# A change to a kernel

A Trainium2 kernel in raw Bass. Each change is traced through the code before it is run; then its result is given, and at the end why.

## The inputs

The reference program's inputs, by name, type and shape:

~~~text
x: float32 [32, 64, 128]
ctx_1024: float32 [32, 64, 128]
L0_attn_Wq: float32 [128, 128]
L0_attn_Wk: float32 [128, 128]
L0_attn_Wv: float32 [128, 128]
L0_attn_Wo: float32 [128, 128]
L0_attn_lq1: float32 [8]
L0_attn_lk1: float32 [8]
L0_attn_lq2: float32 [8]
L0_attn_lk2: float32 [8]
L0_attn_ln_g: float32 [16]
L0_attn_ln_b: float32 [16]
L0_xattn_wq_w: float32 [128, 128]
L0_xattn_wq_b: float32 [128]
L0_xattn_wk_w: float32 [128, 128]
L0_xattn_wk_b: float32 [128]
L0_xattn_wv_w: float32 [128, 128]
L0_xattn_wv_b: float32 [128]
L0_xattn_wo_w: float32 [128, 128]
L0_xattn_wo_b: float32 [128]
L0_ffn_gate_w: float32 [8, 128]
L0_ffn_expert_w: float32 [8, 128, 128]
L0_ffn_expert_b: float32 [8, 128]
L0_ffn_combine_w: float32 [128, 128]
L1_attn_in_proj_weight: float32 [3072, 128]
L1_attn_in_proj_bias: float32 [3072]
L1_attn_out_proj_weight: float32 [128, 1024]
L1_attn_out_proj_bias: float32 [128]
L1_xattn_W: float32 [128, 256]
L1_xattn_b: float32 [128]
L1_ffn_gamma: float32 [128]
L1_ffn_beta: float32 [128]
L1_ffn_router_w: float32 [8, 128]
L1_ffn_W1: float32 [8, 128, 512]
L1_ffn_W2: float32 [8, 512, 128]
~~~

## The kernel

This version passes the check below. Parts that the changes do not touch are left out, as marked.

~~~python
from contextlib import ExitStack
import numpy as np
import concourse.bass as bass
from concourse import mybir
F32 = mybir.dt.float32
BF16 = mybir.dt.bfloat16
U32 = mybir.dt.uint32
ACT = mybir.ActivationFunctionType
ALU = mybir.AluOpType
AX = mybir.AxisListType
P = 128
B, S, E = 32, 64, 128
NT = B * S // P
LN_EPS = 1e-5
CHUNK = 512
NPAIR, HD, VD = 8, 8, 16
H1, D1 = 16, 64
NJ = H1 // 2
NE = 8
FF = 512
NF = FF // P
LAM_INIT = 0.8 - 0.6 * float(np.exp(-0.3 * 12))
ROUTER_TEMP = 1.5
MASKED = -1e30
def ge(engine, semaphore, value):
    if not isinstance(value, int) or value > 0:
        engine.wait_ge(semaphore, value)
def upto(value, most):
    return min(value, most) if isinstance(value, int) else value
def pipelined(engine, parts, n=NT):
    most, least = max(lag for lag, _ in parts), min(lag for lag, _ in parts)
    def step(i, parity):
        for lag, part in parts:
            if not isinstance(i, int) or 0 <= i + lag < n:
                part(i + lag, (parity + lag) % 2)
    lo, hi = 2 - least, n - most
    hi -= (hi - lo) % 2
    for i in range(-most, lo):
        step(i, i % 2)
    with engine.Fori(lo, hi - 1, 2) as i:
        step(i, lo % 2)
        step(i + 1, (lo + 1) % 2)
    for i in range(hi, n - least):
        step(i, i % 2)
class Norm:
    def __init__(self, nc, ctx, tag):
        self.nc = nc
        sb = lambda name, shape: ctx.enter_context(nc.sbuf_tensor(f"{tag}_{name}", shape, F32))
        sem = lambda name: ctx.enter_context(nc.semaphore(f"{tag}_{name}"))
        self.y, self.out = sb("y", [P, P]), sb("normed", [P, P])
        self.stats, self.mv, self.rstd = sb("stats", [P, 6]), sb("mv", [P, 2]), sb("rstd", [P, 2])
        self.y_ready, self.stats_ready, self.mv_ready = sem("y_ready"), sem("stats_ready"), sem("mv_ready")
        self.rstd_ready, self.normed = sem("rstd_ready"), sem("normed_ready")
    def statistics(self, dve, t, src, residual):
        nc = self.nc
        ge(dve, self.normed, t)
        nc.vector.tensor_tensor(self.y[:], src, residual, ALU.add).then_inc(self.y_ready, 1)
        dve.wait_ge(self.y_ready, t + 1)
        self.moments(dve, t, self.y[:])
    def moments(self, dve, t, src):
        nc = self.nc
        nc.vector.bn_stats(self.stats[:], src).then_inc(self.stats_ready, 1)
        dve.wait_ge(self.stats_ready, t + 1)
        dve.nop(nofuse=True)
        nc.vector.bn_aggr(self.mv[:], self.stats[:]).then_inc(self.mv_ready, 1)
    def power(self, pool, t, neghalf, eps):
        nc = self.nc
        pool.wait_ge(self.mv_ready, t + 1)
        ge(pool, self.normed, t)
        nc.gpsimd.tensor_tensor(self.rstd[:, 0:1], self.mv[:, 1:2], eps, ALU.add).then_inc(self.rstd_ready, 1)
        pool.wait_ge(self.rstd_ready, 2 * t + 1)
        nc.gpsimd.tensor_tensor(self.rstd[:, 1:2], self.rstd[:, 0:1], neghalf, ALU.pow).then_inc(self.rstd_ready, 1)
    def scaling(self, dve, t, src=None, dst=None):
        dve.wait_ge(self.rstd_ready, 2 * t + 2)
        self.nc.vector.tensor_scalar(self.out[:] if dst is None else dst, self.y[:] if src is None else src, self.mv[:, 0:1],
                                     self.rstd[:, 1:2], ALU.subtract, ALU.mult).then_inc(self.normed, 1)
def pair_attention(nc, banks, self_diff, w, q_src, kv_src, km, vb, residual, res_next, xt_next, c, logits=None):
    tag = "self" if self_diff else "cross"
    with ExitStack() as ctx:
        def sb(name, shape, dt=F32):
            return ctx.enter_context(nc.sbuf_tensor(f"{tag}_{name}", shape, dt))
        def sem(name):
            return ctx.enter_context(nc.semaphore(f"{tag}_{name}"))
# ... lines 84 to 96 left out
        norm = Norm(nc, ctx, tag)
# ... lines 98 to 119 left out
        YLAG = -2 if self_diff else -1
        block = ctx.enter_context(nc.Block())
        @block.tensor
        def _(pe):
# ... lines 124 to 129 left out
            if self_diff:
                pe.wait_ge(lam_step, 5)
            def scores(t, p):
                ge(pe, vb_ready, 2 * t)
                pe.wait_ge(xdup_ready, t + 1)
# ... lines 135 to 143 left out
            def transposes(t, p):
                for u in range(2):
                    pe.wait_ge(prob_ready, 2 * t + u + 1)
                    ge(pe, probt_ready, 2 * (t - 1) + u + 1)
                    for j in range(4):
                        last = nc.tensor.transpose(ps_t[u][:, P * j:P * (j + 1)], prob[:, u, P * j:P * (j + 1)], c["ident"])
                    last.then_inc(transp_done, 1)
            def weighted(t, p):
                ge(pe, on_ready, 2 * t)
                for u in range(2):
                    pe.wait_ge(probt_ready, 2 * t + u + 1)
                    pe.wait_ge(vb_ready, 2 * t + u + 1)
                    for j in range(4):
                        last = nc.tensor.matmul(ps_o[:, 136 * u + 34 * j:136 * u + 34 * (j + 1)],
                                                probt[:, u, P * j:P * (j + 1)],
                                                vb[:, 2 * t + u, j].rearrange("p h d -> p (h d)"), start=True, stop=True)
                    last.then_inc(pv_done, 1)
            def combine(t, p):
                pe.wait_ge(on_ready, 2 * t + 2)
                if self_diff:
                    ge(pe, norm.y_ready, t - 1)
                    for u in range(2):
                        last = nc.tensor.matmul(ps_d[:, 0:P], comb[:, u, :], on[:, u].rearrange("p h d -> p (h d)"),
                                                start=u == 0, stop=u == 1)
                else:
                    ge(pe, norm.y_ready, t)
                    for u in range(2):
                        last = nc.tensor.matmul(ps_d[:, S * u:S * (u + 1)], on[:, u].rearrange("p h d -> p (h d)"),
                                                c["both"], start=True, stop=True)
                last.then_inc(comb_done, 1)
            def back(t, p):
                pe.wait_ge(norm.normed, t + 1)
                ge(pe, xt_ready, t)
                if self_diff:
                    pe.wait_ge(ot_ready, t + 1)
                else:
                    ge(pe, gate_out, t)
                nc.tensor.transpose(ps_a[:, 0:P], norm.out[:], c["ident"]).then_inc(back_done, 1)
            def heads_back(t, p):
                pe.wait_ge(hn_done, t + 1)
                ge(pe, ot_ready, t)
                ge(pe, xt_ready, t - 1)
                nc.tensor.transpose(ps_a[:, P:2 * P], hn_o[:].rearrange("p h d -> p (h d)"), c["ident"]).then_inc(hnt_done, 1)
            def project(t, p):
                pe.wait_ge(ot_ready, t + 1)
                if self_diff:
                    pe.wait_ge(hn_step, upto(3 * (t + 1) + 2, 3 * (NT - 1) + 2))
                nc.tensor.matmul(ps_d[:, P:2 * P], ot[:], w["o"], start=True, stop=True).then_inc(wo_done, 1)
            def gate(t, p):
                pe.wait_ge(xnt_ready, t + 1)
                pe.wait_ge(xt_ready, t + 1)
                nc.tensor.matmul(ps_a[:, 2 * P:2 * P + NE], xnt[:], w["gate"], start=True, stop=True).then_inc(gate_done, 1)
            if self_diff:
                pipelined(pe, [(1, scores), (-1, combine), (-3, back), (-2, heads_back), (0, transposes), (-2, project),
                               (0, weighted)])
            else:
                pipelined(pe, [(1, scores), (-1, combine), (-2, back), (0, transposes), (-1, project), (-2, gate),
                               (0, weighted)])
        @block.vector
        def _(dve):
            if self_diff:
# ... lines 205 to 212 left out
                for u in range(2):
                    nc.vector.scalar_tensor_tensor(comb[:, u, :], c["second"][:, u, :], lam[:, 4:5], c["first"][:, u, :],
                                                   ALU.mult, ALU.add).then_inc(lam_step, 1)
            def softmax(t, p):
                for u in range(2):
                    pe_tile = ps_s[u][:].rearrange("p (h k) -> p h k", h=NPAIR)
                    dve.wait_ge(scores_done, 2 * t + u + 1)
                    ge(dve, score_ready, 2 * (t - 1) + u + 1)
                    nc.vector.reduce_max(top[:, u, :], pe_tile, axis=AX.X).then_inc(top_ready, 1)
                    dve.wait_ge(top_ready, 2 * t + u + 1)
                    ge(dve, prob_ready, 2 * (t - 1) + u + 1)
                    nc.vector.tensor_tensor(score[:, u].rearrange("p (h k) -> p h k", h=NPAIR), pe_tile,
                                            top[:, u, :].unsqueeze(2).broadcast_to([P, NPAIR, S]),
                                            ALU.subtract).then_inc(score_ready, 1)
# ... lines 227 to 265 left out
            def head_scale(t, p):
                dve.wait_ge(hn_rstd, 2 * t + 2)
                ge(dve, hnt_done, t)
                nc.vector.tensor_tensor(hn_o[:], hn_c[:], hn_r[:, 1, :].unsqueeze(2).broadcast_to([P, NPAIR, VD]),
                                        ALU.mult).then_inc(hn_done, 1)
            def statistics(t, p):
                dve.wait_ge(wo_done, t + 1)
                norm.statistics(dve, t, ps_d[:, P:2 * P], residual(t))
            def scaling(t, p):
                ge(dve, back_done, t)
                ge(dve, res_ready, t)
                norm.scaling(dve, t)
            if self_diff:
                dve.wait_ge(ones_ready, 1)
                pipelined(dve, [(1, softmax), (-1, head_centre), (1, value_blocks), (-2, statistics), (-1, head_scale),
                                (0, over_sums), (-2, scaling)])
            else:
                pipelined(dve, [(1, softmax), (-1, statistics), (1, value_blocks), (0, over_sums), (-1, scaling)])
        @block.scalar
        def _(act):
            for n in range(8):
                act.wait_ge(proj_done, n + 1)
                dst = (kt if n < 4 else qt)[:, CHUNK * (n % 4):CHUNK * (n % 4 + 1)]
                bias = w["kb"] if n < 4 else w["qb"]
                if bias is None:
                    nc.scalar.activation(dst, ps_s[n % 2][:], ACT.Copy).then_inc(proj_out, 1)
                else:
                    nc.scalar.activation(dst, ps_s[n % 2][:], ACT.Identity, bias=bias).then_inc(proj_out, 1)
            if self_diff:
                act.wait_ge(lam_step, 2)
                nc.scalar.activation(lam[:, 2:4], lam[:, 0:2], ACT.Exp).then_inc(lam_exp, 1)
            def tokens_twice(t, p):
                ge(act, values_done, 2 * (t - 1))
                nc.scalar.activation(xdup[:, p], kv_src[:, bass.ds(P * t, P)].rearrange("p (u s) -> p u s", u=2).unsqueeze(2)
                                     .broadcast_to([P, 2, 2, S]), ACT.Copy).then_inc(xdup_ready, 1)
            def queries(t, p):
                ge(act, scores_done, 2 * (t - 1))
                for a in range(2):
                    nc.scalar.activation(q2[:, p, :, a, :], qt[:, bass.ds(P * t, P)].rearrange("p (u s) -> p u s", u=2),
                                         ACT.Copy, scale=c["parity"][:, a:a + 1]).then_inc(q2_ready, 1)
            def exponent(t, p):
                for u in range(2):
                    act.wait_ge(score_ready, 2 * t + u + 1)
                    ge(act, transp_done, 2 * (t - 1) + u + 1)
                    nc.scalar.activation(prob[:, u, :], score[:, u, :], ACT.Exp).then_inc(prob_ready, 1)
            def probs_t(t, p):
                for u in range(2):
                    act.wait_ge(transp_done, 2 * t + u + 1)
                    ge(act, pv_done, 2 * (t - 1) + u + 1)
                    nc.scalar.activation(probt[:, u, :], ps_t[u][:], ACT.Copy).then_inc(probt_ready, 1)
            def feature_major(t, p):
                act.wait_ge(back_done, t + 1)
                if self_diff:
                    act.wait_ge(hnt_done, upto(t + 2, NT))
                else:
                    ge(act, gate_done, t)
                    nc.scalar.activation(xnt[:], ps_a[:, 0:P], ACT.Copy).then_inc(xnt_ready, 1)
                nc.scalar.activation(xt_next[:, bass.ds(P * t, P)], ps_a[:, 0:P], ACT.Copy).then_inc(xt_ready, 1)
            def outputs_t(t, p):
                if self_diff:
                    act.wait_ge(hnt_done, t + 1)
                    ge(act, wo_done, t)
                    nc.scalar.activation(ot[:], ps_a[:, P:2 * P], ACT.Identity, bias=w["ob"], scale=w["og"]).then_inc(ot_ready, 1)
                else:
                    act.wait_ge(comb_done, t + 1)
                    ge(act, wo_done, t)
                    nc.scalar.activation(ot[:], ps_d[:, 0:P], ACT.Identity, bias=w["vb"]).then_inc(ot_ready, 1)
            def gate_logits(t, p):
                act.wait_ge(gate_done, t + 1)
                nc.scalar.activation(logits[:, t, :], ps_a[:, 2 * P:2 * P + NE], ACT.Copy).then_inc(gate_out, 1)
            if self_diff:
                pipelined(act, [(-3, feature_major), (-2, outputs_t), (0, probs_t), (1, exponent), (2, tokens_twice), (2, queries)])
            else:
                pipelined(act, [(-1, outputs_t), (-2, feature_major), (0, probs_t), (1, exponent), (2, tokens_twice), (2, queries), (-2, gate_logits)])
        @block.gpsimd
        def _(pool):
            pool.wait_ge(proj_out, 4)
            def keys(t, p):
                for u in range(2):
                    nc.gpsimd.tensor_tensor(km[:, 2 * t + u, :].rearrange("p (h k) -> p h k", h=NPAIR),
                                            kt[:, bass.ds(P * t + S * u, S)].unsqueeze(1).broadcast_to([P, NPAIR, S]),
                                            c["pair"].unsqueeze(2).broadcast_to([P, NPAIR, S]), ALU.mult).then_inc(km_ready, 1)
            def head_power(t, p):
                pool.wait_ge(hn_var, t + 1)
                ge(pool, hn_done, t)
                nc.gpsimd.tensor_tensor(hn_r[:, 0, :], hn_v[:], c["eps"], ALU.add).then_inc(hn_rstd, 1)
                pool.wait_ge(hn_rstd, 2 * t + 1)
                nc.gpsimd.tensor_tensor(hn_r[:, 1, :], hn_r[:, 0, :], c["neghalf"], ALU.pow).then_inc(hn_rstd, 1)
            def power(t, p):
                norm.power(pool, t, c["neghalf"][:, 0:1], c["eps"][:, 0:1])
            def keep_residual(t, p):
                pool.wait_ge(norm.normed, t + 1)
                if self_diff:
                    nc.gpsimd.tensor_tensor(res_next[:, t, :], norm.out[:], w["next_bias"], ALU.add).then_inc(res_ready, 1)
                else:
                    nc.gpsimd.tensor_copy(res_next[:, t, :], norm.out[:]).then_inc(res_ready, 1)
            if self_diff:
                pipelined(pool, [(-1, head_power), (-2, power), (3, keys), (-2, keep_residual)])
            else:
                pipelined(pool, [(-1, power), (3, keys), (-1, keep_residual)])
            pool.wait_ge(res_ready, NT)
def route(nc, ctx, tag, logits, iota, temp):
    sb = lambda name, shape, dt=F32: ctx.enter_context(nc.sbuf_tensor(f"{tag}_{name}", shape, dt))
    sem = lambda name: ctx.enter_context(nc.semaphore(f"{tag}_{name}"))
# ... lines 370 to 376 left out
    def before(dve):
        for t in range(NT):
            nc.vector.max(ranked[:, t, :], logits[:, t, :]).then_inc(step, 1)
        for t in range(NT):
            dve.wait_ge(step, t + 1)
            nc.vector.max_index(place[:, t, :], ranked[:, t, :], logits[:, t, :]).then_inc(step, 1)
        nc.vector.tensor_tensor(ex[:], ranked[:], ranked[:, :, 0:1].broadcast_to([P, NT, NE]), ALU.subtract).then_inc(ready, 1)
    def exponent(act):
        act.wait_ge(ready, 1)
        nc.scalar.activation(ex[:], ex[:], ACT.Exp, scale=1.0 / temp).then_inc(exped, 1)
    def after(dve):
# ... lines 388 to 404 left out
        dve.wait_ge(weights_ready, 1)
    return before, exponent, after, weight
def first_experts(nc, banks, w, xt, x_res, logits, xpos, c):
    with ExitStack() as ctx:
        def sb(name, shape, dt=F32):
            return ctx.enter_context(nc.sbuf_tensor(f"moe_{name}", shape, dt))
        def sem(name):
            return ctx.enter_context(nc.semaphore(f"moe_{name}"))
# ... lines 413 to 416 left out
        norm = Norm(nc, ctx, "moe")
        before, exponent, after, weight = route(nc, ctx, "moe_route", logits, c["iota"], 1.0)
        xs_ready, expert_done, silu_ready = sem("xs_ready"), sem("expert_done"), sem("silu_ready")
        mix_step, mt_done, mt_ready, comb_done = sem("mix_step"), sem("mt_done"), sem("mt_ready"), sem("comb_done")
# ... lines 421 to 425 left out
        def _(pe):
            def experts(t, p):
                pe.wait_ge(xs_ready, t + 1)
                for h in range(2):
                    ge(pe, silu_ready, 2 * (t - 2) + h + 1)
                    cols = slice(CHUNK * h, CHUNK * (h + 1))
                    nc.tensor.matmul(ps_e[2 * p + h][:], c["ones3"], w["eb3"][:, cols], start=True, stop=False)
                    nc.tensor.matmul(ps_e[2 * p + h][:], xs[:, p], w["expert"][:, cols], start=False, stop=True).then_inc(expert_done, 1)
            def mixed_t(t, p):
                pe.wait_ge(mix_step, NE * (t + 1))
                ge(pe, mt_ready, t)
                for k in range(2):
                    last = nc.tensor.matmul(ps_m[:, 0:P], mixed[:, p, k], c["ident"], start=k == 0, stop=k == 1)
                last.then_inc(mt_done, 1)
            def combine(t, p):
                pe.wait_ge(mt_ready, t + 1)
                ge(pe, norm.y_ready, t)
                nc.tensor.matmul(ps_y[:, 0:P], mixt[:], w["combine"], start=True, stop=True).then_inc(comb_done, 1)
            def back(t, p):
                pe.wait_ge(norm.normed, t + 1)
                ge(pe, xp_ready, t)
                nc.tensor.transpose(ps_b[:, 0:P], norm.out[:], c["ident"]).then_inc(back_done, 1)
            pipelined(pe, [(-1, combine), (-2, back), (1, experts), (0, mixed_t)])
        @block.scalar
        def _(act):
            exponent(act)
            def silu(t, p):
                for h in range(2):
                    act.wait_ge(expert_done, 2 * t + h + 1)
                    ge(act, mix_step, NE * (t - 2) + 4 * h + 4)
                    nc.scalar.activation(act_out[:, p, 4 * h:4 * h + 4, :], ps_e[2 * p + h][:].rearrange("p (e d) -> p e d", e=4),
                                         ACT.Silu).then_inc(silu_ready, 1)
            def mixed_t(t, p):
                act.wait_ge(mt_done, t + 1)
                ge(act, comb_done, t)
                nc.scalar.activation(mixt[:], ps_m[:, 0:P], ACT.Copy).then_inc(mt_ready, 1)
            def positions(t, p):
                act.wait_ge(back_done, t + 1)
                nc.scalar.activation(xpos_v[:, bass.ds(2 * t, 2), :], ps_b[:, 0:P].rearrange("f (s p) -> f s p", s=2),
                                     ACT.Copy).then_inc(xp_ready, 1)
            pipelined(act, [(-1, mixed_t), (-2, positions), (1, silu)])
        @block.vector
        def _(dve):
            before(dve)
            after(dve)
            def mix(t, p):
                for e in range(NE):
                    if e % 4 == 0:
                        dve.wait_ge(silu_ready, 2 * t + e // 4 + 1)
                    if e == 0:
                        ge(dve, mt_done, t - 1)
                    if e < 2:
                        ins = nc.vector.tensor_scalar(mixed[:, p, e], act_out[:, p, e, :], weight[:, t, e:e + 1], None, ALU.mult)
                    else:
                        dve.wait_ge(mix_step, NE * t + e - 1)
                        ins = nc.vector.scalar_tensor_tensor(mixed[:, p, e % 2], act_out[:, p, e, :], weight[:, t, e:e + 1],
                                                             mixed[:, p, e % 2],
                                                             ALU.mult, ALU.add)
                    ins.then_inc(mix_step, 1)
            def statistics(t, p):
                dve.wait_ge(comb_done, t + 1)
                norm.statistics(dve, t, ps_y[:, 0:P], x_res[:, t, :])
            def scaling(t, p):
                ge(dve, back_done, t)
                norm.scaling(dve, t)
            pipelined(dve, [(-1, statistics), (0, mix), (-1, scaling)])
        @block.gpsimd
        def _(pool):
            def tokens(t, p):
                ge(pool, expert_done, 2 * (t - 1))
                nc.gpsimd.tensor_copy(xs[:, p], xt[:, bass.ds(P * t, P)]).then_inc(xs_ready, 1)
            def power(t, p):
                norm.power(pool, t, c["neghalf"][:, 0:1], c["eps"][:, 0:1])
            pipelined(pool, [(-1, power), (2, tokens)])
def sequence_attention(nc, banks, w, xpos, ct, res, res_next, xt_next, c):
    with ExitStack() as ctx:
        def sb(name, shape, dt=F32):
            return ctx.enter_context(nc.sbuf_tensor(f"seq_{name}", shape, dt))
        def sem(name):
            return ctx.enter_context(nc.semaphore(f"seq_{name}"))
        xg = sb("xg", [P, 2, 2, P])
        q2 = sb("q2", [P, 2, NJ, 4, 2, B])
        kg = sb("kg", [P, 2, NJ, P])
        vg = sb("vg", [P, 2, 2, 4, P])
        qb = sb("qb", [P, 2, NJ, 4])
        score = sb("score", [P, 2, NJ, 2, B])
        prob = sb("prob", [P, 2, NJ, S])
        probn = sb("probn", [P, 2, NJ, S])
        probt = sb("probt", [P, 2, 4, P])
        top, total, rsum = sb("top", [P, 2, NJ]), sb("total", [P, 2, NJ]), sb("rsum", [P, 2, NJ])
        ot = sb("ot", [P, 2, 4, 2, 2, 2, B])
        csum, context = sb("csum", [P, 4, B]), sb("context", [P, P])
        norm = Norm(nc, ctx, "seq")
        ps_p, ps_s, ps_t, ps_o, ps_y = banks[0:2], banks[2:4], banks[4], banks[5:7], banks[7]
        xg_ready, q_done, k_done, v_done = sem("xg_ready"), sem("q_done"), sem("k_done"), sem("v_done")
# ... lines 521 to 523 left out
        transp_done, probt_ready, pv_done, ot_ready = sem("transp_done"), sem("probt_ready"), sem("pv_done"), sem("ot_ready")
        wo_done, rest_done, rest_ready = sem("wo_done"), sem("rest_done"), sem("rest_ready")
        back_done, xt_ready, res_ready = sem("back_done"), sem("xt_ready"), sem("res_ready")
        context_done = sem("context_done")
        block = ctx.enter_context(nc.Block())
        @block.tensor
        def _(pe):
            def queries(n):
                def part(t, p):
                    pe.wait_ge(xg_ready, 2 * t + 1)
                    ge(pe, v_out, 2 * t - 1 + n)
                    for j in range(4):
                        col = P * (4 * n + j)
                        last = nc.tensor.matmul(ps_p[n][:, P * j:P * (j + 1)], w["in"][:, col:col + P], xg[:, p, 0, :],
                                                start=True, stop=True)
                    last.then_inc(q_done, 1)
                return part
            def keys(n):
                def part(t, p):
                    pe.wait_ge(q_out, 4 * t + 2 + 2 * n)
                    for j in range(4):
                        col = P * (NJ + 4 * n + j)
                        last = nc.tensor.matmul(ps_p[n][:, P * j:P * (j + 1)], w["in"][:, col:col + P], xg[:, p, 0, :],
                                                start=True, stop=True)
                    last.then_inc(k_done, 1)
                return part
            def values(n):
                def part(t, p):
                    pe.wait_ge(xg_ready, 2 * t + 2)
                    pe.wait_ge(k_out, 8 * t + 4 + 4 * n)
                    nc.tensor.matmul(ps_p[n][:], xg[:, p, n, :],
                                     w["in"][:, 2 * H1 * D1:].rearrange("p (j a d) -> p a j d", a=2, d=P)[:, n],
                                     start=True, stop=True).then_inc(v_done, 1)
                return part
            def scores(t, p):
                pe.wait_ge(q_out, 4 * t + 4)
                pe.wait_ge(k_out, 8 * t + 8)
# ... lines 561 to 569 left out
            def transposes(n):
                def part(t, p):
                    pe.wait_ge(probn_ready, 2 * t + n + 1)
                    ge(pe, probt_ready, 2 * t + n)
                    if n == 0:
                        ge(pe, xt_ready, t - 2)
                    for j in range(4):
                        last = nc.tensor.transpose(ps_t[:, P * j:P * (j + 1)],
                                                   probn[:, n, 2 * j:2 * j + 2].rearrange("p a k -> p (a k)"), c["ident"])
                    last.then_inc(transp_done, 1)
                return part
            def weighted(n):
                def part(t, p):
                    pe.wait_ge(probt_ready, 2 * t + n + 1)
                    pe.wait_ge(v_out, 2 * t + 2)
                    ge(pe, ot_ready, 8 * t + 4 * n)
                    for jj in range(4):
                        for s in range(2):
                            rows = slice(64 * s, 64 * (s + 1))
                            last = nc.tensor.matmul(ps_o[s][:, P * jj:P * (jj + 1)], vg[rows, p, s ^ n, jj, :], probt[rows, n, jj, :],
                                                    start=True, stop=True)
                    last.then_inc(pv_done, 1)
                return part
            def project(t, p):
                pe.wait_ge(ot_ready, 8 * t + 8)
                pe.wait_ge(rest_ready, upto(t + 4, NT))
                ge(pe, norm.y_ready, t)
                for j in range(NJ):
                    last = nc.tensor.matmul(ps_y[:, 0:P], ot[:, p, j // 2, j % 2].rearrange("p n b s -> p (n b s)"), w["out"][:, j, :],
                                            start=j == 0, stop=j == NJ - 1)
                last.then_inc(wo_done, 1)
            def residual_t(t, p):
                pe.wait_ge(xg_ready, 2 * t + 1)
                ge(pe, rest_ready, t)
                ge(pe, norm.y_ready, t - 3)
                nc.tensor.transpose(ps_y[:, P:2 * P], xg[:, p, 0, :], c["ident"]).then_inc(rest_done, 1)
            def back(t, p):
                pe.wait_ge(norm.normed, t + 1)
                pe.wait_ge(probt_ready, upto(2 * (t + 3), 2 * NT))
                ge(pe, xt_ready, t)
                nc.tensor.transpose(ps_t[:, 0:P], norm.out[:], c["ident"]).then_inc(back_done, 1)
            pe.wait_ge(setup, 5)
            nc.tensor.matmul(ps_s[0][:, 0:P], csum[:].rearrange("f r b -> f (r b)"), w["x_w2"], start=True, stop=True
                             ).then_inc(context_done, 1)
            pe.wait_ge(setup, 6)
            pipelined(pe, [(1, scores), (2, queries(0)), (2, queries(1)), (0, transposes(0)), (2, keys(0)), (0, transposes(1)),
                           (2, keys(1)), (0, weighted(0)), (2, values(0)), (2, values(1)), (2, residual_t), (0, weighted(1)),
                           (-1, project), (-2, back)])
        @block.vector
        def _(dve):
            nc.vector.memset(score[:], MASKED).then_inc(setup, 1)
            for a in range(2):
                nc.vector.tensor_scalar(qb[:, a], w["in_b"][:, 0:NJ].unsqueeze(2).broadcast_to([P, NJ, 4]), c["h2"][:, a:a + 1],
                                        None, ALU.mult).then_inc(setup, 1)
            nc.vector.reduce_sum(csum[:, 0, :], ct.rearrange("f (b s) -> f b s", b=B), axis=AX.X).then_inc(setup, 1)
            dve.wait_ge(setup, 4)
            nc.vector.tensor_copy(csum[:, 1:4, :], csum[:, 0:1, :].broadcast_to([P, 3, B])).then_inc(setup, 1)
            dve.wait_ge(context_done, 1)
            nc.vector.scalar_tensor_tensor(context[:], ps_s[0][:, 0:P], 1.0 / S, w["x_b"], ALU.mult, ALU.add).then_inc(setup, 1)
            dve.wait_ge(setup, 6)
            def residual(t, p):
                dve.wait_ge(rest_done, t + 1)
                nc.vector.tensor_tensor(res[:, t, :], ps_y[:, P:2 * P], w["out_b"], ALU.add).then_inc(rest_ready, 1)
            def queries(n):
                def part(t, p):
                    dve.wait_ge(q_done, 2 * t + n + 1)
                    ge(dve, scores_done, 2 * (t - 1))
                    for a in range(2):
                        bias = qb[:, a, 4 * n:4 * n + 4].rearrange("p j b -> p (j b)").unsqueeze(2).broadcast_to([P, 16, B])
                        nc.vector.scalar_tensor_tensor(q2[:, p, 4 * n:4 * n + 4, :, a, :].rearrange("p j b s -> p (j b) s"),
                                                       ps_p[n][:].rearrange("p (j s) -> p j s", s=B), c["h2"][:, a:a + 1], bias,
                                                       ALU.mult, ALU.add).then_inc(q_out, 1)
                return part
            def values(n):
                def part(t, p):
                    dve.wait_ge(v_done, 2 * t + n + 1)
                    ge(dve, pv_done, 2 * (t - 1))
                    nc.vector.tensor_tensor(vg[:, p, n], ps_p[n][:].rearrange("p (j d) -> p j d", j=4),
                                            w["v_b"].rearrange("p (j a d) -> p a j d", a=2, d=P)[:, n], ALU.add).then_inc(v_out, 1)
                return part
            def softmax(t, p):
                for n in range(2):
                    dve.wait_ge(scores_done, 2 * t + n + 1)
                    ge(dve, prob_ready, 2 * (t - 1) + n + 1)
                    for b in range(2):
                        rows = slice(64 * b, 64 * (b + 1))
                        src = ps_s[n][rows].rearrange("p (j b s) -> p j b s", j=NJ, b=2)[:, :, b, :]
                        ge(dve, score_ready, 4 * (t - 1) + 2 * n + b + 1)
                        nc.vector.reduce_max(top[rows, n, :], src, axis=AX.X).then_inc(top_ready, 1)
                    for b in range(2):
                        rows = slice(64 * b, 64 * (b + 1))
                        src = ps_s[n][rows].rearrange("p (j b s) -> p j b s", j=NJ, b=2)[:, :, b, :]
                        dve.wait_ge(top_ready, 4 * t + 2 * n + b + 1)
                        nc.vector.tensor_tensor(score[rows, n, :, b, :], src, top[rows, n, :].unsqueeze(2).broadcast_to([64, NJ, B]),
                                                ALU.subtract).then_inc(score_ready, 1)
            def sums(t, p):
                for n in range(2):
                    dve.wait_ge(prob_ready, 2 * t + n + 1)
                    ge(dve, probn_ready, 2 * (t - 1) + n + 1)
                    nc.vector.reduce_sum(total[:, n, :], prob[:, n], axis=AX.X).then_inc(total_ready, 1)
                    dve.wait_ge(total_ready, 2 * t + n + 1)
                    nc.vector.reciprocal(rsum[:, n, :], total[:, n, :]).then_inc(rsum_ready, 1)
            def statistics(t, p):
                dve.wait_ge(wo_done, t + 1)
                norm.statistics(dve, t, ps_y[:, 0:P], res[:, t, :])
            def scaling(t, p):
                ge(dve, back_done, t)
                ge(dve, res_ready, t)
                norm.scaling(dve, t)
            pipelined(dve, [(1, softmax), (2, queries(0)), (2, queries(1)), (1, sums), (2, values(0)), (2, values(1)),
                            (2, residual), (-1, statistics), (-1, scaling)])
        @block.scalar
        def _(act):
            def exponent(t, p):
                for n in range(2):
                    act.wait_ge(score_ready, 4 * t + 2 * n + 2)
                    ge(act, probn_ready, 2 * (t - 1) + n + 1)
                    nc.scalar.activation(prob[:, n], score[:, n].rearrange("p j b s -> p j (b s)"), ACT.Exp).then_inc(prob_ready, 1)
            def keys(n):
                def part(t, p):
                    act.wait_ge(k_done, 2 * t + n + 1)
                    ge(act, scores_done, 2 * (t - 1))
                    for j in range(4 * n, 4 * n + 4):
                        nc.scalar.activation(kg[:, p, j, :], ps_p[n][:, P * (j % 4):P * (j % 4 + 1)], ACT.Identity,
                                             bias=w["in_b"][:, NJ + j:NJ + j + 1]).then_inc(k_out, 1)
                return part
            def probs_t(n):
                def part(t, p):
                    act.wait_ge(transp_done, 2 * t + n + 1)
                    ge(act, pv_done, 2 * (t - 1) + n + 1)
                    nc.scalar.activation(probt[:, n], ps_t[:].rearrange("p (j q) -> p j q", j=4), ACT.Copy).then_inc(probt_ready, 1)
                return part
            def outputs_t(n):
                def part(t, p):
                    act.wait_ge(pv_done, 2 * t + n + 1)
                    ge(act, wo_done, t - 1)
                    for s in range(2):
                        for a in range(2):
                            rows = slice(64 * a, 64 * (a + 1))
                            src = ps_o[s][rows].rearrange("p (j b a s) -> p j b a s", j=4, b=2, a=2)[:, :, :, a, :]
                            nc.scalar.activation(ot[rows, p, :, s ^ n, n], src, ACT.Copy).then_inc(ot_ready, 1)
                return part
            def feature_major(t, p):
                act.wait_ge(back_done, t + 1)
                nc.scalar.activation(xt_next[:, bass.ds(P * t, P)], ps_t[:, 0:P], ACT.Copy).then_inc(xt_ready, 1)
            pipelined(act, [(0, probs_t(0)), (2, keys(0)), (0, probs_t(1)), (1, exponent), (2, keys(1)), (0, outputs_t(0)),
                            (0, outputs_t(1)), (-2, feature_major)])
        @block.gpsimd
        def _(pool):
            def tokens(t, p):
                ge(pool, v_done, 2 * (t - 1))
                ge(pool, rest_done, t - 1)
                nc.gpsimd.tensor_copy(xg[:, p, 0, :], xpos[:, bass.ds(P * t, P)]).then_inc(xg_ready, 1)
                nc.gpsimd.tensor_copy(xg[:, p, 1, 0:S], xpos[:, bass.ds(P * t + S, S)])
                nc.gpsimd.tensor_copy(xg[:, p, 1, S:P], xpos[:, bass.ds(P * t, S)]).then_inc(xg_ready, 1)
            def normalise(t, p):
                for n in range(2):
                    pool.wait_ge(rsum_ready, 2 * t + n + 1)
                    ge(pool, transp_done, 2 * (t - 1) + n + 1)
                    nc.gpsimd.tensor_tensor(probn[:, n], prob[:, n], rsum[:, n, :].unsqueeze(2).broadcast_to([P, NJ, S]),
                                            ALU.mult).then_inc(probn_ready, 1)
            def power(t, p):
                norm.power(pool, t, c["neghalf"][:, 0:1], c["eps"][:, 0:1])
            def keep_residual(t, p):
                pool.wait_ge(norm.normed, t + 1)
                nc.gpsimd.tensor_tensor(res_next[:, t, :], norm.out[:], context[:], ALU.add).then_inc(res_ready, 1)
            pool.wait_ge(setup, 6)
            pipelined(pool, [(1, normalise), (3, tokens), (-1, power), (-1, keep_residual)])
            pool.wait_ge(res_ready, NT)
def position_linear(nc, banks, w, xt, x_res, logits, xn_next, res_next, c):
    with ExitStack() as ctx:
        def sb(name, shape, dt=F32):
            return ctx.enter_context(nc.sbuf_tensor(f"lin_{name}", shape, dt))
        def sem(name):
            return ctx.enter_context(nc.semaphore(f"lin_{name}"))
# ... lines 745 to 751 left out
        def _(pe):
            def linear(t, p):
                pe.wait_ge(xs_ready, t + 1)
                ge(pe, outer.y_ready, t)
                nc.tensor.matmul(ps_y[:, 0:P], xs[:], w["x_w1"], start=True, stop=True).then_inc(lin_done, 1)
            def back(t, p):
                pe.wait_ge(inner.normed, t + 1)
                ge(pe, xn_ready, t)
                nc.tensor.transpose(ps_b[:, 0:P], inner.out[:], c["ident"]).then_inc(back_done, 1)
            def gate(t, p):
                pe.wait_ge(xnt_ready, t + 1)
                ge(pe, gate_out, t)
                nc.tensor.matmul(ps_g[:, 0:NE], xnt[:], w["router"], start=True, stop=True).then_inc(gate_done, 1)
            pipelined(pe, [(1, linear), (-1, back), (-2, gate)])
        @block.vector
        def _(dve):
            def statistics(t, p):
                dve.wait_ge(lin_done, t + 1)
                outer.statistics(dve, t, ps_y[:, 0:P], x_res[:, t, :])
            def inner_scaling(t, p):
                ge(dve, back_done, t)
                inner.scaling(dve, t, outer.out[:])
            def scaling(t, p):
                ge(dve, inner.normed, t)
                ge(dve, kept, t)
                outer.scaling(dve, t)
            def inner_statistics(t, p):
                dve.wait_ge(outer.normed, t + 1)
                inner.moments(dve, t, outer.out[:])
            pipelined(dve, [(0, statistics), (-1, inner_scaling), (0, scaling), (0, inner_statistics)])
        @block.scalar
        def _(act):
            def feature_major(t, p):
                act.wait_ge(back_done, t + 1)
                ge(act, gate_done, t)
                nc.scalar.activation(xnt[:], ps_b[:, 0:P], ACT.Identity, bias=w["beta"], scale=w["gamma"]).then_inc(xnt_ready, 1)
                nc.scalar.activation(xn_next[:, bass.ds(P * t, P)], ps_b[:, 0:P], ACT.Identity, bias=w["beta"],
                                     scale=w["gamma"]).then_inc(xn_ready, 1)
            def gate_logits(t, p):
                act.wait_ge(gate_done, t + 1)
                nc.scalar.activation(logits[:, t, :], ps_g[:, 0:NE], ACT.Copy).then_inc(gate_out, 1)
            pipelined(act, [(-1, feature_major), (-2, gate_logits)])
        @block.gpsimd
        def _(pool):
            def tokens(t, p):
                ge(pool, lin_done, t)
                nc.gpsimd.tensor_copy(xs[:], xt[:, bass.ds(P * t, P)]).then_inc(xs_ready, 1)
            def powers(t, p):
                outer.power(pool, t, c["neghalf"][:, 0:1], c["eps"][:, 0:1])
                inner.power(pool, t, c["neghalf"][:, 0:1], c["eps"][:, 0:1])
            def keep(t, p):
                nc.gpsimd.tensor_tensor(res_next[:, t, :], outer.out[:], outer.out[:], ALU.add).then_inc(kept, 1)
            pipelined(pool, [(0, powers), (0, keep), (2, tokens)])
            pool.wait_ge(kept, NT)
def last_experts(nc, banks, w1_dram, w2_dram, xn, acc, logits, out_dram, c):
    with ExitStack() as ctx:
        def sb(name, shape, dt=F32):
            return ctx.enter_context(nc.sbuf_tensor(f"ffn_{name}", shape, dt))
        def sem(name):
            return ctx.enter_context(nc.semaphore(f"ffn_{name}"))
# ... lines 812 to 815 left out
        norm = Norm(nc, ctx, "ffn")
        before, exponent, after, weight = route(nc, ctx, "ffn_route", logits, c["iota"], ROUTER_TEMP)
        w_in = [sem(f"w_in{k}") for k in range(2)]
        hid_done, silu_ready, out_done, acc_ready, out_sent = sem("hid_done"), sem("silu_ready"), sem("out_done"), sem("acc_ready"), sem("out_sent")
        ps_h, ps_z = banks[0:2], banks[2:4]
        CH = B * S // CHUNK
        block = ctx.enter_context(nc.Block())
        def experts(engine, pair):
            pair(0)
            with engine.Fori(1, NE // 2 - 1) as i:
                pair(i)
            pair(NE // 2 - 1)
        @block.sync
        def _(sp):
            for e in range(NE):
                ge(sp, out_done, CH * (e - 1))
                ge(sp, w_in[e % 2], 32 * (e // 2))
                sp.dma_start(w1[:, e % 2, :], w1_dram[e]).then_inc(w_in[e % 2], 16)
                sp.dma_start(w2[:, e % 2], w2_dram[e].rearrange("(f p) d -> p f d", p=P)).then_inc(w_in[e % 2], 16)
            for t in range(NT):
                sp.wait_ge(norm.normed, t + 1)
                sp.dma_start(out_dram[:, 4 * t:4 * t + 4, :].rearrange("s p d -> p s d"), yout[:, t, :]).then_inc(out_sent, 16)
            sp.wait_ge(out_sent, 16 * NT)
        @block.tensor
        def _(pe):
            def hidden(i, k, ch):
                q = 2 * CH * i + CH * k + ch
                pe.wait_ge(w_in[k], 32 * (i + 1))
                for f in range(NF):
                    ge(pe, silu_ready, NF * q + f - 1)
                    nc.tensor.matmul(ps_h[f % 2][:], w1[:, k, P * f:P * (f + 1)], xn[:, CHUNK * ch:CHUNK * (ch + 1)],
                                     start=True, stop=True).then_inc(hid_done, 1)
            def output(i, k, ch):
                q = 2 * CH * i + CH * k + ch
                pe.wait_ge(silu_ready, NF * (q + 1))
                ge(pe, acc_ready, q - 1)
                for tt in range(4):
                    for f in range(NF):
                        last = nc.tensor.matmul(ps_z[q_parity(ch)][:, P * tt:P * (tt + 1)], ht[:, q_parity(ch), f, P * tt:P * (tt + 1)],
                                                w2[:, k, f, :], start=f == 0, stop=f == NF - 1)
                last.then_inc(out_done, 1)
            def pair(i):
                for u in range(2 * CH):
                    if u < 2 * CH - 1:
                        hidden(i, (u + 1) // CH, (u + 1) % CH)
                    elif not isinstance(i, int) or i < NE // 2 - 1:
                        hidden(i + 1, 0, 0)
                    output(i, u // CH, u % CH)
            hidden(0, 0, 0)
            experts(pe, pair)
        @block.scalar
        def _(act):
            exponent(act)
            def pair(i):
                for u in range(2 * CH):
                    q = 2 * CH * i + u
                    ge(act, out_done, q - 1)
                    for f in range(NF):
                        act.wait_ge(hid_done, NF * q + f + 1)
                        nc.scalar.activation(ht[:, u % 2, f, :], ps_h[f % 2][:], ACT.Silu).then_inc(silu_ready, 1)
            experts(act, pair)
        @block.vector
        def _(dve):
            before(dve)
            after(dve)
            def pair(i):
                for u in range(2 * CH):
                    q = 2 * CH * i + u
                    dve.wait_ge(out_done, q + 1)
                    ge(dve, acc_ready, q - CH + 1)
                    for tt in range(4):
                        t = 4 * (u % CH) + tt
                        e = 2 * i + u // CH
                        last = nc.vector.scalar_tensor_tensor(acc[:, t, :], ps_z[u % 2][:, P * tt:P * (tt + 1)],
                                                              weight[:, t, bass.ds(e, 1)], acc[:, t, :], ALU.mult, ALU.add)
                    last.then_inc(acc_ready, 1)
            experts(dve, pair)
            def statistics(t, p):
                if isinstance(t, int) and t == 0:
                    dve.wait_ge(acc_ready, CH * NE)
                ge(dve, norm.normed, t)
                norm.moments(dve, t, acc[:, t, :])
            def scaling(t, p):
                norm.scaling(dve, t, acc[:, t, :], yout[:, t, :])
            pipelined(dve, [(0, statistics), (0, scaling)])
        @block.gpsimd
        def _(pool):
            pipelined(pool, [(0, lambda t, p: norm.power(pool, t, c["neghalf"][:, 0:1], c["eps"][:, 0:1]))])
def q_parity(ch):
    return ch % 2
def build(nc, a, out_dram):
    with ExitStack() as ctx:
        def sb(name, shape, dt=F32):
            return ctx.enter_context(nc.sbuf_tensor(name, shape, dt))
        banks = [ctx.enter_context(nc.psum_tensor(f"bank{n}", [P, CHUNK], F32)) for n in range(8)]
# ... lines 911 to 924 left out
        loaded = ctx.enter_context(nc.semaphore("loaded"))
        loaded_late = ctx.enter_context(nc.semaphore("loaded_late"))
        split = ctx.enter_context(nc.semaphore("split"))
        with ExitStack() as parts:
            part = [parts.enter_context(nc.sbuf_tensor(f"eb_part{n}", [3, NE * P], F32)) for n in range(3)]
            short = [parts.enter_context(nc.sbuf_tensor(f"eb_short{n}", [3, NE * P], BF16)) for n in range(3)]
            block = parts.enter_context(nc.Block())
            @block.sync
            def _(sp):
                for name in early:
                    sp.dma_start(held[name][:], a[name]).then_inc(loaded, 16)
                sp.dma_start(xt_a[:], a["xt"]).then_inc(loaded, 16)
                sp.dma_start(res_a[:], a["x"].rearrange("(t p) d -> p t d", p=P)).then_inc(loaded, 16)
                for name in late:
                    sp.dma_start(held[name][:], a[name]).then_inc(loaded_late, 16)
                sp.dma_start(ct[:], a["ct"]).then_inc(loaded_late, 16)
                sp.wait_ge(loaded, 16 * (len(early) + 2))
            @block.vector
            def _(dve):
                dve.wait_ge(loaded, 16 * (len(early) + 2))
                n = 0
                nc.vector.memset(ones3[:], 1.0)
                for k in range(3):
                    src = held["eb"][:] if k == 0 else part[k - 1][:]
                    if n:
                        dve.wait_ge(split, n)
                    nc.vector.tensor_copy(short[k][:], src).then_inc(split, 1)
                    n += 1
                    dve.wait_ge(split, n)
                    nc.vector.tensor_tensor(part[k][:], src, short[k][:], ALU.subtract).then_inc(split, 1)
                    n += 1
                sel = held["third"]
                dve.wait_ge(split, n)
                nc.vector.tensor_scalar(eb3[:], short[0][:], sel[:, 0:1], None, ALU.mult).then_inc(split, 1)
                for k in (1, 2):
                    n += 1
                    dve.wait_ge(split, n)
                    nc.vector.scalar_tensor_tensor(eb3[:], short[k][:], sel[:, k:k + 1], eb3[:], ALU.mult, ALU.add).then_inc(split, 1)
# ... lines 963 to 966 left out
        with ExitStack() as keys:
            km = keys.enter_context(nc.sbuf_tensor("km", [P, B, CHUNK], F32))
            vb = keys.enter_context(nc.sbuf_tensor("vb", [P, B, 4, 2, VD + 1], F32))
# ... lines 970 to 975 left out
                def _(sp):
                    sp.wait_ge(loaded_late, late_ready)
            w = {"q": h["cross_q"], "k": h["cross_k"], "v": h["cross_v"], "o": h["cross_o"], "qb": h["cross_qb"],
                 "kb": h["cross_kb"], "vb": h["cross_vb"], "gate": h["gate"]}
            pair_attention(nc, banks, False, w, xt_b, ct, km, vb, lambda t: res_b[:, t, :], res_a, xt_a, c, logits)
        w = {"eb3": eb3[:], "expert": h["expert"], "combine": h["combine"]}
        first_experts(nc, banks, w, xt_a, res_a, logits, xt_b, c)
        w = {"in": h["in"], "in_b": h["in_b"], "v_b": h["v_b"], "out": h["out"], "out_b": h["out_b"],
# ... lines 984 to 988 left out
def constants():
# ... lines 990 to 993 left out
    par = (p // S)[:, None, None]
    return {
        "ident": f(np.eye(P)),
        "pair": f(p[:, None] // VD == np.arange(NPAIR)),
# ... lines 998 to 1008 left out
def kernel(**inputs):
# ... lines 1010 to 1014 left out
    arrays = {
# ... lines 1016 to 1020 left out
        "ln_g": np.tile(v["L0_attn_ln_g"], NPAIR).reshape(P, 1), "ln_b": np.tile(v["L0_attn_ln_b"], NPAIR).reshape(P, 1),
# ... lines 1022 to 1038 left out
    a = {name: nc.dram_tensor(f"in_{name}", x.shape, mybir.dt.from_np(x.dtype), kind="ExternalInput").ap()
         for name, x in arrays.items()}
    out = nc.dram_tensor("out", (B, S, E), F32, kind="ExternalOutput").ap()
# ... lines 1042 to 1045 left out
~~~

## The check

Each version is built for the chip and then run in the instruction-level simulator with its race detector on. The run must end, and the outputs must be finite and agree with the reference within bounds. A version can fail by a data race, a semaphore race, a deadlock, NaN or inf, wrong values, a read of memory that it has not written, or a refusal by the build. The simulator fills memory that was never written with NaN and refuses most reads of bytes that still belong to an earlier tile. The race detector takes semaphore waits and drains, with what follows from them, as order. Queue order serves between TensorE's matmuls and transposes, except in the row-tile case below; on another engine it does not order a compute instruction's write after an earlier compute instruction's read, whatever the distance. It also counts as data races, when nothing orders them, two engines on one PSUM bank and 32-partition quadrant, reads included; two matmuls from different row tiles of one tiling mode into one bank and quadrant; and two Pool instructions in which different Q7 cores both read or both write the same 16 partitions, the cores being counted from each operand's start partition. A wait on an engine's compute instruction covers its earlier compute instructions. Most reads of SBUF or PSUM bytes last written under another tensor's name are refused, padding included.

## Change 1, to the kernel above

~~~diff
--- before.py
+++ after.py
@@ -445,7 +445,7 @@
                 pe.wait_ge(norm.normed, t + 1)
                 ge(pe, xp_ready, t)
                 nc.tensor.transpose(ps_b[:, 0:P], norm.out[:], c["ident"]).then_inc(back_done, 1)
-            pipelined(pe, [(-1, combine), (-2, back), (1, experts), (0, mixed_t)])
+            pipelined(pe, [(-1, combine), (-2, back), (2, experts), (0, mixed_t)])
         @block.scalar
         def _(act):
             exponent(act)
@@ -463,7 +463,7 @@
                 act.wait_ge(back_done, t + 1)
                 nc.scalar.activation(xpos_v[:, bass.ds(2 * t, 2), :], ps_b[:, 0:P].rearrange("f (s p) -> f s p", s=2),
                                      ACT.Copy).then_inc(xp_ready, 1)
-            pipelined(act, [(-1, mixed_t), (-2, positions), (1, silu)])
+            pipelined(act, [(-1, mixed_t), (-2, positions), (2, silu)])
         @block.vector
         def _(dve):
             before(dve)
@@ -488,7 +488,7 @@
             def scaling(t, p):
                 ge(dve, back_done, t)
                 norm.scaling(dve, t)
-            pipelined(dve, [(-1, statistics), (0, mix), (-1, scaling)])
+            pipelined(dve, [(-1, statistics), (1, mix), (-1, scaling)])
         @block.gpsimd
         def _(pool):
             def tokens(t, p):
@@ -496,7 +496,7 @@
                 nc.gpsimd.tensor_copy(xs[:, p], xt[:, bass.ds(P * t, P)]).then_inc(xs_ready, 1)
             def power(t, p):
                 norm.power(pool, t, c["neghalf"][:, 0:1], c["eps"][:, 0:1])
-            pipelined(pool, [(-1, power), (2, tokens)])
+            pipelined(pool, [(3, tokens), (-1, power)])
 def sequence_attention(nc, banks, w, xpos, ct, res, res_next, xt_next, c):
     with ExitStack() as ctx:
         def sb(name, shape, dt=F32):
@@ -592,7 +592,7 @@
                 return part
             def project(t, p):
                 pe.wait_ge(ot_ready, 8 * t + 8)
-                pe.wait_ge(rest_ready, upto(t + 4, NT))
+                pe.wait_ge(rest_ready, upto(t + 3, NT))
                 ge(pe, norm.y_ready, t)
                 for j in range(NJ):
                     last = nc.tensor.matmul(ps_y[:, 0:P], ot[:, p, j // 2, j % 2].rearrange("p n b s -> p (n b s)"), w["out"][:, j, :],
@@ -612,9 +612,9 @@
             nc.tensor.matmul(ps_s[0][:, 0:P], csum[:].rearrange("f r b -> f (r b)"), w["x_w2"], start=True, stop=True
                              ).then_inc(context_done, 1)
             pe.wait_ge(setup, 6)
-            pipelined(pe, [(1, scores), (2, queries(0)), (2, queries(1)), (0, transposes(0)), (2, keys(0)), (0, transposes(1)),
-                           (2, keys(1)), (0, weighted(0)), (2, values(0)), (2, values(1)), (2, residual_t), (0, weighted(1)),
-                           (-1, project), (-2, back)])
+            pipelined(pe, [(1, scores), (2, queries(0)), (2, queries(1)), (-1, project), (0, transposes(0)), (2, keys(0)),
+                           (0, transposes(1)), (2, keys(1)), (0, weighted(0)), (2, values(0)), (2, values(1)), (2, residual_t),
+                           (0, weighted(1)), (-2, back)])
         @block.vector
         def _(dve):
             nc.vector.memset(score[:], MASKED).then_inc(setup, 1)
@@ -647,8 +647,8 @@
                     nc.vector.tensor_tensor(vg[:, p, n], ps_p[n][:].rearrange("p (j d) -> p j d", j=4),
                                             w["v_b"].rearrange("p (j a d) -> p a j d", a=2, d=P)[:, n], ALU.add).then_inc(v_out, 1)
                 return part
-            def softmax(t, p):
-                for n in range(2):
+            def softmax(n):
+                def part(t, p):
                     dve.wait_ge(scores_done, 2 * t + n + 1)
                     ge(dve, prob_ready, 2 * (t - 1) + n + 1)
                     for b in range(2):
@@ -662,6 +662,7 @@
                         dve.wait_ge(top_ready, 4 * t + 2 * n + b + 1)
                         nc.vector.tensor_tensor(score[rows, n, :, b, :], src, top[rows, n, :].unsqueeze(2).broadcast_to([64, NJ, B]),
                                                 ALU.subtract).then_inc(score_ready, 1)
+                return part
             def sums(t, p):
                 for n in range(2):
                     dve.wait_ge(prob_ready, 2 * t + n + 1)
@@ -676,8 +677,8 @@
                 ge(dve, back_done, t)
                 ge(dve, res_ready, t)
                 norm.scaling(dve, t)
-            pipelined(dve, [(1, softmax), (2, queries(0)), (2, queries(1)), (1, sums), (2, values(0)), (2, values(1)),
-                            (2, residual), (-1, statistics), (-1, scaling)])
+            pipelined(dve, [(1, softmax(0)), (2, queries(0)), (2, queries(1)), (1, softmax(1)), (-1, statistics), (1, sums),
+                            (2, values(0)), (-1, scaling), (2, values(1)), (2, residual)])
         @block.scalar
         def _(act):
             def exponent(t, p):
@@ -712,7 +713,7 @@
             def feature_major(t, p):
                 act.wait_ge(back_done, t + 1)
                 nc.scalar.activation(xt_next[:, bass.ds(P * t, P)], ps_t[:, 0:P], ACT.Copy).then_inc(xt_ready, 1)
-            pipelined(act, [(0, probs_t(0)), (2, keys(0)), (0, probs_t(1)), (1, exponent), (2, keys(1)), (0, outputs_t(0)),
+            pipelined(act, [(0, probs_t(0)), (2, keys(0)), (0, probs_t(1)), (2, keys(1)), (1, exponent), (0, outputs_t(0)),
                             (0, outputs_t(1)), (-2, feature_major)])
         @block.gpsimd
         def _(pool):
~~~

### Trace

1. The diff, hunk by hunk.
- first_experts PE: `experts` lag 1 -> 2 (banks `ps_e`, `xs`, `expert_done`).
- first_experts ACT: `silu` lag 1 -> 2 (`act_out`, `silu_ready`).
- first_experts DVE: `mix` lag 0 -> 1 (`mixed`, `mix_step`).
- first_experts Pool: `tokens` lag 2 -> 3, now placed before `power`.
- sequence_attention `project`: the wait on `rest_ready` goes from t+4 to t+3.
- sequence_attention PE list: `project` moves from after `weighted(1)` to before `transposes(0)`, and so ahead of `residual_t` (bank `ps_y`).
- sequence_attention DVE: `softmax` is split by n; `statistics` and `scaling` move earlier.
- sequence_attention ACT: `keys(1)` now comes before `exponent`.

2. Loop bounds in first_experts. PE and ACT have most=2 and least=-2, so lo=4 and hi=14. DVE has most=1 and least=-1, so lo=3 and hi=15. Pool has most=3 and least=-1, so lo=3 and hi=13. All spans are even, and parity follows `(parity + lag) % 2`, so slot p equals t mod 2 everywhere.

3. Are the two slots of first_experts still safe at the longer lead?
- `tokens(t)` waits `expert_done` 2(t-1), which means experts(t-2) has finished with that `xs` slot.
- `experts(t)` half h waits `silu_ready` 2(t-2)+h+1, which frees `ps_e[2p+h]`.
- `silu(t)` waits `mix_step` NE*(t-2)+4h+4, which frees that half of `act_out`.
- `mix(t)` waits `mt_done` t-1, so mixed_t(t-2) has read `mixed[p]`.

The guards count tiles, not lags, so the data stays protected. The bank assignment of `ps_m`, `ps_y` and `ps_b` is in left-out lines, but no assignment is changed.

4. Can first_experts deadlock? In trip i, PE runs combine(i-1), back(i-2), experts(i+2), mixed_t(i).
- experts(i+2) needs silu(i), from ACT trip i-2, and tokens(i+2), from Pool trip i-1.
- mixed_t(i) needs mix(i), from DVE trip i-1, and `mt_ready` i from ACT mixed_t(i-1), which heads ACT trip i.
- silu(i+2) needs mix(i), from DVE trip i-1.
- mix(i+1) needs silu(i+1), from ACT trip i-1, and mixed_t(i-1), from PE trip i-1.
- Pool tokens(i+3) needs experts(i+1), from PE trip i-1, so power(i-1) behind it is not held by its own trip.

At the start, tokens(0) runs at i=-3, experts(0) and silu(0) at i=-2, mix(0) at i=-1, and silu(2) at i=0. Every need points backward, so no cycle appears.

5. sequence_attention, `project`. PE trip i is now scores(i+1), queries(i+2), project(i-1), transposes(0)(i), keys(0), transposes(1), keys(1), weighted(0)(i), values(0) and (1)(i+2), residual_t(i+2), weighted(1)(i), back(i-2). Is t+3 enough? Before project(i-1), the last transpose put in the bank was residual_t(i+1), and its reader residual(i+1) brings `rest_ready` to i+2 = t+3. The changed wait covers that DVE read. In the loop i goes from 4 to 13, so t+3 is at most 15; the clamp is not needed there.

6. The partner guard, `residual_t`: `ge(pe, norm.y_ready, t - 3)`, not changed. It writes `ps_y[:, P:2 * P]`; `project` writes `ps_y[:, 0:P]`, and DVE `statistics` reads that half. With t=i+2 the wait asks for `y_ready` i-1, which means statistics(i-2) is done. That matched an order in which project(i-1) came later in the trip. Now project(i-1) has already been issued, and its reader statistics(i-1) brings `y_ready` only to i. Does something else make residual_t(i+2) follow that read?

7. Trip i=1: project(0) is issued, then residual_t(3). Its own waits are `xg_ready` 7, `rest_ready` 3 and `y_ready` 0; the last is skipped by `ge`. The waits of the PE parts in between:
- transposes(0)(1) and (1)(1): `probn_ready` 3 and 4, from Pool normalise(1) in trip 0, fed by DVE sums(1) in trip 0; `probt_ready` 2 and 3 from ACT.
- keys(0)(3) and keys(1)(3): `q_out` 14 and 16, from DVE queries(3), which stand before statistics(0) in the DVE list.
- weighted(0)(1): `probt_ready` 3, `v_out` 4 and `ot_ready` 8, from trip 0 or from ACT.
- values(0)(3) and (1)(3): `xg_ready` 8, from tokens(3) at Pool trip 0, and `k_out` 28 and 32, from ACT keys(3).

ACT keys(1)(3) now precedes exponent(2), and its own `scores_done` 4 comes from PE. None of these waits is signalled by statistics(0) or by anything DVE issues after it.

8. Could Pool carry the order indirectly? tokens(3) runs in Pool trip 0, after normalise(1) and before power(0), which belongs to Pool trip 1. So `xg_ready` 7 and 8 do not imply `y_ready` 1. The `rest_ready` 3 comes from residual(2) in DVE trip 0. No path remains.

9. Hence the PE transpose of residual_t(3) into `ps_y` and the DVE add reading `ps_y[:, 0:P]` in statistics(0) are unordered. The columns are disjoint, but the bank and all four quadrants are the same. The Trainium skill's PSUM page says different engines on one bank and quadrant at once raise a collision even with disjoint columns. A middle trip, i=6, repeats it: residual_t(8) asks for `y_ready` 5 while statistics(5) gives 6. The last residual_t, t=15 at i=13, asks for 12 while statistics(12) gives 13.

10. The remaining moves: does a hang come first? statistics(i-1) needs project(i-1), whose `ot_ready` 8i and `rest_ready` i+2 come from trip i-1. scaling(i-1) needs back(i-2) at the end of PE trip i; of DVE's trip i, the PE parts ahead of it need queries(i+2) and, through exponent(i+1) ahead of outputs_t(0)(i) on ACT, softmax(0) and softmax(1) for i+1, all already issued by DVE. values(1) and residual(i+2) stand after scaling on DVE, but PE trip i does not wait for them. sums(i+1) needs exponent(i+1), which follows keys(1)(i+2) on ACT, fed by `q_out`. No cycle is seen; part of `scores` is left out.

11. Split softmax: queries(i+2) overwrite `q2` only after `scores_done` 2(i+1), so scores(i) has released that slot. `top` and `score` keep their per-n waits.

12. Weighing: the lead change in first_experts closes on its tile counts. The moved `project` leaves residual_t one `y_ready` short, from the first trip in which both run. A data race on the `ps_y` bank is forecast, detected by missing order rather than by luck of timing.

Verdict before the run: it fails with a data race (chance of passing: 4 in 100).

### Result

The version failed with a data race.

~~~text
PsumBankConflict: PSUM bank conflict (core 0): PE WRITE(bank7) and the earlier DVE READ(bank7) both use PSUM bank 7, partitions 0-31, and nothing orders them: the earlier instruction is DVE instruction #874 and engine PE is only synchronized with DVE instructions through #869.
Prior Instruction I-4975 : DVE TensorTensor wait:S[seq_wo_done]>=1 out=[dt.float32@seq_y_set:[[128, 128], [1, 128]]] in=[dt.float32@bank7_set:[[512, 128], [1, 128]], dt.float32@res_a_set:[[2048, 128], [1, 128]]] op=AluOpType.add  update:S[seq_y_ready]++1
Current Instruction I-4189 :  PE Matmult wait:S[seq_rest_ready]>=3 out=[dt.float32@bank7_set+128:[[512, 128], [1, 128]]] in=[dt.float32@w_ident_set:[[128, 128], [1, 128]], dt.float32@seq_xg_set+256:[[512, 128], [1, 128]]] start_tensor_calc=True stop_tensor_calc=True is_transpose=True tile_size=(128, 128) tile_position=(0, 0)  update:S[seq_rest_done]++1
~~~

## Trying a fix

Step 9 found it: DVE #874 is statistics(0) reading bank7, and PE's matmult waiting for `rest_ready` 3 is `residual_t(3)`. Moving `project` left `t - 3` one short. `residual_t` must wait for `y_ready` `t - 2`, which preserves the earlier project; no other printed partner guard is short.

~~~diff
--- before.py
+++ after.py
@@ -602,5 +602,5 @@
                 pe.wait_ge(xg_ready, 2 * t + 1)
                 ge(pe, rest_ready, t)
-                ge(pe, norm.y_ready, t - 3)
+                ge(pe, norm.y_ready, t - 2)
                 nc.tensor.transpose(ps_y[:, P:2 * P], xg[:, p, 0, :], c["ident"]).then_inc(rest_done, 1)
             def back(t, p):
~~~

In trip i, `residual_t(i+2)` now waits for `y_ready` i, the add of statistics(i-1). That add follows project(i-1), already issued, and stands on DVE before values, scaling and residual. Its `normed` i-1 needs only trip i-1, so no cycle is seen; the last such wait asks 13. The risk is a later fault that this race hid, in the split softmax, the moved keys or a left-out line. Chance of passing: 92 in 100.

The patched version passed the check.

The run confirms that `t - 2` closes the race without a deadlock; the patched version was not run on a chip. It cures the fault with no higher count than the bank needs and keeps every move. One overlap it removes, `residual_t(i+2)` with the add in `statistics(i-1)`, is the one that the shared bank forbids. Issuing `project` after `residual_t` again, with `t + 4` and the old DVE list, would undo a part. No run tested the other hunks alone.

## Why change 1 failed

In the passing kernel `t - 3` was enough: `project(i-1)` came after `residual_t(i+2)`, so the newest `project` before that write was `project(i-2)`, whose reader `statistics(i-2)` gives `y_ready` i-1. The wait `upto(t + 4, NT)` in `project` covered the other side.

The rule, two engines on one bank and quadrant, comes from the check and the Trainium skill's PSUM page. On a chip an overlap would raise `PSUM_COLLISION` and corrupt reads; whether the two would overlap in time is not run.

The trace in hindsight. Steps 6 and 7 decided it, and step 8 rightly closed the indirect route through Pool.

Two false details, neither affecting the result. Step 4, "Every need points backward": `mt_ready` i comes from ACT `mixed_t(i-1)` in trip i, the same trip. Step 7, "from trip 0 or from ACT": `v_out` 4 comes from DVE `values(1)` for t=1, in trip -1.

Steps 3 and 10 rested partly on left-out lines, the bank assignment in `first_experts` and part of `scores`. The patched version passes with only the `residual_t` wait altered, so the longer lead, the split softmax and the moved `keys(1)` showed no fault under the check when run together.

To carry over. When a reorder swaps two PE writers that share a PSUM bank, recount the wait of both writers against the other's DVE reader: if each pair changes places once in a trip and the old counts were exact, the writer moved earlier may wait for one tile less, and its partner must wait for one tile more unless another wait already orders it.
